# A change to a kernel

A Trainium2 kernel in raw Bass. Each change is traced through the code before it is run; then its result is given, and at the end why.

## The inputs

From the reference program:

~~~python
kernel_name = 'mk_conv_attn_hybrid_d2_conv_nchw384_bd3b13'
~~~

The reference program's inputs, by name, type and shape:

~~~text
x: float32 [8, 384, 32, 32]
L0_conv_norm_w: float32 [384]
L0_conv_in_proj_w: float32 [768, 384]
L0_conv_conv1d_w: float32 [384, 4]
L0_conv_conv1d_b: float32 [384]
L0_conv_x_proj_w: float32 [56, 384]
L0_conv_dt_proj_w: float32 [384, 24]
L0_conv_dt_proj_b: float32 [384]
L0_conv_A_log: float32 [384, 16]
L0_conv_D_param: float32 [384]
L0_conv_out_proj_w: float32 [384, 384]
L0_conv_scale_mod: float32 [1]
L0_conv_dw_w: float32 [384, 3, 3]
L0_conv_dw_b: float32 [384]
L0_conv_res_scale: float32 [1]
L1_attn_Wq: float32 [384, 384]
L1_attn_bq: float32 [384]
L1_attn_Wk: float32 [384, 384]
L1_attn_bk: float32 [384]
L1_attn_Wv: float32 [384, 384]
L1_attn_bv: float32 [384]
L1_attn_Wo: float32 [384, 384]
L1_attn_bo: float32 [384]
L1_ffn_c_fc_1: float32 [1536, 32]
L1_ffn_c_fc_2: float32 [1, 12]
L1_ffn_c_proj_1: float32 [32, 1536]
L1_ffn_c_proj_2: float32 [12, 1]
~~~

## The kernel

This version passes the check below. Parts that the changes do not touch are left out, as marked.

~~~python
from contextlib import ExitStack
import concourse.bass as bass
from concourse import mybir
F32 = mybir.dt.float32
BF16 = mybir.dt.bfloat16
ALU = mybir.AluOpType
ACT = mybir.ActivationFunctionType
AX = mybir.AxisListType.X
NB, C, HH, WW = 8, 384, 32, 32
L = HH * WW
KT = C // 128
HALF = L // 2
NS = 16
NTAP = 4
RANK = 24
NH, DH = 6, 64
QT = L // 128
FF = 1536
NF = FF // 128
KI = 32
WP = WW + 2
UP = L + 2 * (NTAP - 1)
ROWS = 2 * NS * KT
DROWS = NS * KT
VK = KT - 1
VROWS = 2 * NS * VK
(V_NW, V_CB, V_DTB, V_D, V_DWB, V_BQ, V_BK, V_BV, V_BO) = range(9)
V_CW, V_DW, V_A = 9, 13, 22
NV = V_A + NS
GROUPS = []
for _h in range(0, NH, 2):
    for _g in (_h, _h + 1):
        GROUPS += [[(_g, QT - 1, 0)]] + [[(_g, i, 0), (_g, QT - 2 - i, 128 * (i + 1))] for i in range(QT // 2 - 1)]
    GROUPS.append([(_h, QT // 2 - 1, 0), (_h + 1, QT // 2 - 1, HALF)])
NG = len(GROUPS)
NPJ = 20
FGRP = 3
NFG = NF // FGRP
ITEMS = (
    [("step_in", k, 0.5) for k in range(KT)] + [("step_log", 0, 1.0)] + [("step_sum", k, 0.4) for k in range(KT)]
    + [("ln_mean", 0, 0.8), ("ln_var", 0, 0.9), ("ln_scale", 0, 0.9)]
    + [("proj", t, 0.75) for t in range(NPJ)]
    + [x for p in range(NG + 1) for x in (("scores", p, 0.9), ("values", p, 0.9))]
    + [("ctx_t", g, 0.4) for g in range(6)]
    + [("wo", t, 0.75) for t in range(6)]
    + [("ln_mean", 1, 0.8), ("ln_var", 1, 0.9), ("ln_scale", 1, 0.9), ("mlp_in", 0, 1.5)]
    + [x for c in range(2) for x in [("mlp", c * (NFG + 1) + q, 1.6) for q in range(NFG + 1)] + [("mlp_out", c, 0.7)]]
    + [("next_square", 0, 0.8), ("next_mean", 0, 1.0), ("next_norm", 0, 1.0)]
)
def slots():
    total = sum(w for _, _, w in ITEMS)
    out, at = [[] for _ in range(ROWS)], 0.0
    for kind, n, w in ITEMS:
        out[min(ROWS - 1, int(at * ROWS / total))].append((kind, n))
        at += w
    return out
SLOTS = slots()
NEXT = ("next_square", "next_mean", "next_norm")
STEP = ("step_in", "step_log", "step_sum")
ALONE = [(kind, n) for kind, n, _ in ITEMS if kind not in NEXT + STEP]
def beside(r, layer1, more):
    return [(kind, n) for kind, n in SLOTS[r] if kind in STEP or layer1 and (more or kind not in NEXT)]
def hybrid_block(nc, x, chan, scal, k128, k32, w_in, w_x, w_dt, w_out, wq, wk, wv, wo, fc1, fc2, pr1, pr2, kept, out):
    with ExitStack() as ctx:
        def sb(name, shape, dt=F32):
            return ctx.enter_context(nc.sbuf_tensor(name, shape, dt))
        def sem(name):
            return ctx.enter_context(nc.semaphore(name))
        vec = sb("vec", [128, KT, NV])
        consts = sb("consts", [128, 256])
        ident, ones_c = consts[:, 0:128], consts[:, 128:256]
# ... lines 72 to 94 left out
        hb = [sb(f"hb{i}", [128, L]) for i in range(3)]
        b_sb = sb("b_sb", [128, L])
        bc3 = [sb(f"bc3_{d}", [96, L], BF16) for d in range(2)]
        narrow = sb("narrow", [128, L])
        xr = narrow[0:KI, :]
        dtr = [narrow[32:32 + RANK, :], narrow[96:96 + RANK, :]]
        rr = narrow[64:64 + KI, :]
        early = du_f[:, 0, 0:256]
# ... lines 103 to 107 left out
        prob = sb("prob", [128, L])
        pt = sb("pt", [128, L])
        def tiled(area):
            return area[:, 0:KT * L].rearrange("p (k t) -> p k t", k=KT)
# ... lines 112 to 114 left out
        uc_f = tiled(area2)
        xnext, xsq, rstd = tiled(area2), tiled(area1), prob
        gate = du_f
        soft = [[dA[0], dA[1], b_sb], [tiled(area1)[:, k, :] for k in range(KT)]]
        uc = [uc_f, uc_b]
        du = [du_f, uc_b]
        xn1, xn2 = tiled(xn_area), tiled(area1)
        sq_of = [tiled(area0), tiled(area2)]
        lnx_of = [xn1, xn2]
        qT, kT, ctxT = tiled(area0), tiled(area1), tiled(area0)
        vtok = area2[:, :].rearrange("p (j c) -> p j c", j=QT)
        ctxk = xn_area[:, :].rearrange("p (j c) -> p j c", j=QT)
        hid = area0[:, 0:2 * FGRP * HALF].rearrange("p (s f t) -> p s f t", s=2, f=FGRP)
        pB = ctx.enter_context(nc.psum_tensor("pB", [128, L], F32))
        pC = ctx.enter_context(nc.psum_tensor("pC", [128, L], F32))
        pW = ctx.enter_context(nc.psum_tensor("pW", [128, 4, HALF], F32))
        pS = pW[:, 0:2, :].rearrange("p b t -> p (b t)")
        pT = pW[:, 2:4, :].rearrange("p b t -> p (b t)")
        dt_bank = [pB, pC, pS, pT, pS, pT]
        consts_in, prep_act, prep_dve, prep_pe, prep_pool = (
            sem(n) for n in ("consts_in", "prep_act", "prep_dve", "prep_pe", "prep_pool"))
        x_in, xn_in, win_in, out_dma, kept_out, kept_in = (
            sem(n) for n in ("x_in", "xn_in", "win_in", "out_dma", "kept_out", "kept_in"))
        pad_zero, sq_ready, ms_ready, ms_log, rstd_ready, xn_ready, ip_ready, ip_evac = (
            sem(n) for n in ("pad_zero", "sq_ready", "ms_ready", "ms_log", "rstd_ready", "xn_ready", "ip_ready",
                             "ip_evac"))
        dw_step, dwt_ready, dwp_step, sig_ready, loc_ready, xres_ready, cv_step, uc_ready = (
            sem(n) for n in ("dw_step", "dwt_ready", "dwp_step", "sig_ready", "loc_ready", "xres_ready", "cv_step", "uc_ready"))
        xd_ready, xd_evac, split_step, yd_ready = (sem(n) for n in ("xd_ready", "xd_evac", "split_step", "yd_ready"))
        dt_ready, relu_done, sp_abs, sp_exp, sp_ready, delta_ready, du_ready = (
            sem(n) for n in ("dt_ready", "relu_done", "sp_abs", "sp_exp", "sp_ready", "delta_ready", "du_ready"))
# ... lines 146 to 157 left out
        def at(per, b, n):
            v = b * per + n
            return max(v, 0) if isinstance(v, int) else v
        def latest(b):
            return min(b, NB - 1) if isinstance(b, int) else b
        def samples(eng, iteration):
            iteration(0, True, False, True)
            with eng.Fori(1, NB - 1) as b:
                iteration(b, True, True, True)
            iteration(NB - 1, True, True, False)
            iteration(NB, False, True, False)
        def rows():
            return [(r, r // DROWS, r % DROWS // KT, r % KT) for r in range(ROWS)]
        def flow(d, ap):
            return ap if d == 0 else ap[:, ::-1]
        block = ctx.enter_context(nc.Block())
        @block.sync
        def _(sp):
            def load_next(b):
                sp.dma_start(xnext, x[b].rearrange("(k p) t -> p k t", p=128)).then_inc(xn_in, 16)
            sp.dma_start(ip_w, w_in.rearrange("(k p) e -> p k e", p=128)).then_inc(win_in, 16)
            load_next(0)
            for dst, src in ((vec[:, :, :], chan.rearrange("(k p) v -> p k v", p=128)),
# ... lines 181 to 194 left out
                sp.dma_start(dst, src).then_inc(consts_in, 16)
            def iteration(b, layer0, layer1, more):
                if layer0:
                    sp.wait_ge(xa_ready, at(6, b, 0))
# ... lines 199 to 224 left out
        NCONST = 17 * 16
        @block.tensor
        def _(pe):
# ... lines 228 to 236 left out
            def project(bank, w, cols, src, toks, done):
                for k in range(KT):
                    mm = pe.matmul(bank, w[:, k, cols], src[:, k, toks], start=(k == 0), stop=(k == KT - 1))
                mm.then_inc(done, 1)
            def in_project(b, part):
                if part == 0:
                    pe.wait_ge(xn_ready, at(3, b, 3))
                    pe.wait_ge(rstd_ready, at(1, b, 1))
                    pe.wait_ge(win_in, 16 if isinstance(b, int) else at(16, b, 0))
                else:
                    pe.wait_ge(xa_ready, at(6, b, 0))
                for t in range(6 * part, 6 * part + 6):
                    m, c = t // 2, t % 2
                    if t % 6 >= 4:
                        pe.wait_ge(ip_evac, at(12, b, t - 3))
                    elif t >= 6:
                        pe.wait_ge(ip_evac, at(12, b, 6))
                    for k in range(KT):
                        mm = pe.matmul(pW[:, t % 4, :], ip_w[:, k, 128 * m:128 * m + 128],
                                       xnp[:, k, 1 + 16 * c:17 + 16 * c, 1:1 + WW],
                                       start=(k == 0), stop=(k == KT - 1))
                    mm.then_inc(ip_ready, 1)
            def average(bank, src, toks, done):
                for k in range(KT):
                    mm = pe.matmul(bank, ones_c, src[:, k, toks], start=(k == 0), stop=(k == KT - 1))
                mm.then_inc(done, 1)
            def step_size(b, d, k):
                g = KT * d + k
                pe.wait_ge(xd_evac, at(4, b, 2 + 2 * d))
                if g < 2:
                    pe.wait_ge(m2_done, at(ROWS, b, 0))
                    pe.wait_ge(bsb_ready, at(2 * NS, b, 0))
                if g >= 4:
                    pe.wait_ge(relu_done, at(6, b, g - 1))
                    pe.wait_ge(sp_abs, at(6, b, g - 1))
                for c in range(2):
                    mm = pe.matmul(dt_bank[g][:, c * HALF:(c + 1) * HALF], dt_w[d][:, 128 * k:128 * k + 128],
                                   dtr[d][:, c * HALF:(c + 1) * HALF], start=True, stop=True)
                mm.then_inc(dt_ready, 1)
            def spread(b, d, n, bank, row, done):
                for c in range(2):
                    mm = pe.matmul(bank[:, c * HALF:(c + 1) * HALF], sel_bf[0:96, row:row + 1].broadcast_to([96, 128]),
                                   bc3[d][:, c * HALF:(c + 1) * HALF], start=True, stop=True)
                mm.then_inc(done, 1)
            def spread_b(b, d, n):
                if n == 0:
                    pe.wait_ge(split_step, at(10, b, 5 * (d + 1)))
                if d == 0 and n == 0:
                    pe.wait_ge(relu_done, at(6, b, 2))
                    pe.wait_ge(sp_abs, at(6, b, 2))
                else:
                    pe.wait_ge(m1_done, at(VROWS, b, VK * (NS * d + n)))
                spread(b, d, n, pB, n, b_ready)
            def spread_c(b, d, n):
                if d or n:
                    pe.wait_ge(m2_done, at(ROWS, b, DROWS * d + KT * n))
                spread(b, d, n, pC, NS + n, c_ready)
            def item(kind, n, b):
# ... lines 295 to 297 left out
                elif kind == "ln_mean":
                    for c in range(2):
                        if n == 0:
                            pe.wait_ge(xa_ready, at(6, a, 6))
                            pe.wait_ge(relu_done, at(6, latest(b), 6))
                            pe.wait_ge(sp_abs, at(6, latest(b), 6))
                        else:
                            pe.wait_ge(wo_add, at(6, a, 6))
# ... lines 306 to 386 left out
                    def hidden():
                        pe.wait_ge(xr_evac, at(2, a, 2))
                        if g:
                            pe.wait_ge(h_ready, at(2 * NFG, a, g))
                        if q == 0 and c:
                            pe.wait_ge(x2_ready, at(2, a, c))
                        for f in range(FGRP):
                            ft = FGRP * q + f
                            mm = pe.matmul(pW[:, f, :], fc_w[:, 128 * ft:128 * ft + 128], xr[:, toks],
                                           start=True, stop=True)
                        mm.then_inc(fc_ready, 1)
# ... lines 398 to 408 left out
                elif kind == "mlp_out":
# ... lines 410 to 413 left out
                    mm.then_inc(fo_ready, 1)
                elif kind == "next_mean":
                    pe.wait_ge(x2_ready, at(2, b, 0))
                    pe.wait_ge(xd_evac, at(4, b + 1, 0))
                    pe.wait_ge(sq_ready, at(3, b + 1, 3))
                    for c in range(2):
                        average(pW[:, c, :], xsq, slice(c * HALF, (c + 1) * HALF), ms_ready)
            def iteration(b, layer0, layer1, more):
                if layer0:
                    if isinstance(b, int) and b == 0:
                        item("next_mean", 0, -1)
                        in_project(0, 0)
                    in_project(b, 1)
                    pe.wait_ge(ip_evac, at(12, b, 12))
                    for d in range(2):
                        if d == 1:
                            step_size(b, 0, 0)
                            step_size(b, 0, 1)
                        pe.wait_ge(uc_ready, at(6, b, 3 * d + 3))
                        for c in range(2):
                            for k in range(KT):
                                mm = pe.matmul(pW[0:56, 2 * d + c, :], xp_w[:, k, :],
                                               uc[d][:, k, c * HALF:(c + 1) * HALF], start=(k == 0), stop=(k == KT - 1))
                        mm.then_inc(xd_ready, 1)
                if layer0:
                    step_size(b, 0, 2)
                    spread_b(b, 0, 0)
                    for r, d, n, k in rows():
                        for kind, i in beside(r, layer1, more):
                            item(kind, i, b)
                        if k == 1 and r + KT < ROWS:
                            spread_b(b, (r + KT) // DROWS, (n + 1) % NS)
                        if k == 0:
                            spread_c(b, d, n)
                    if more:
                        if not layer1:
                            item("next_mean", 0, b)
                        in_project(b + 1, 0)
# ... lines 452 to 466 left out
        @block.scalar
        def _(act):
            act.wait_ge(consts_in, NCONST)
            act.wait_ge(prep_pool, 3)
            act.activation(vec[:, :, V_A:V_A + NS], vec[:, :, V_A:V_A + NS], ACT.Exp).then_inc(prep_act, 1)
            act.copy(ident_bf[:, :], ident)
            act.copy(causal_bf[:, :], early[:, 0:128])
            act.copy(sel_bf[:, :], early[:, 128:160]).then_inc(prep_act, 1)
            act.wait_ge(prep_dve, 1)
            def soft_abs(b, d, k):
                if d == 0:
                    act.wait_ge(scan_done, at(ROWS, b, 0))
                    act.wait_ge(m1p_done, at(2 * NS, b, 0))
                    act.wait_ge(delta_ready, at(6, b, 0))
                else:
                    act.wait_ge(cv_step, at(24, b, 24))
                act.wait_ge(dt_ready, at(6, b, 3 * d + k + 1))
                act.activation(soft[d][k][:, :], dt_bank[KT * d + k][:, :], ACT.Abs,
                               bias=vec[:, k, V_DTB:V_DTB + 1]).then_inc(sp_abs, 1)
            def soft_exp(b, d, k):
                act.wait_ge(sp_abs, at(6, b, 3 * d + k + 1))
                act.activation(soft[d][k][:, :], soft[d][k][:, :], ACT.Exp, scale=-1.0).then_inc(sp_exp, 1)
            def soft_log(b, d, k):
                act.wait_ge(sp_exp, at(6, b, 3 * d + k + 1))
                act.activation(soft[d][k][:, :], soft[d][k][:, :], ACT.Ln, bias=1.0).then_inc(sp_ready, 1)
            def decay(b, r):
                d, k = r // DROWS, r % KT
                n = r % DROWS // KT
                act.wait_ge(scan_done, at(ROWS, b, r - 1))
                if r % DROWS < KT:
                    act.wait_ge(delta_ready, at(6, b, 3 * d + 3))
                act.activation(dA[r % 2][:, :], delta[d][:, k, :], ACT.Exp,
                               scale=vec[:, k, V_A + n:V_A + n + 1]).then_inc(da_ready, 1)
            def tap(b, j):
                if j == 0:
                    act.wait_ge(xn_ready, at(3, b, 3))
                    act.wait_ge(m1p_done, at(2 * NS, b, 0))
                    act.wait_ge(y_done, at(ROWS, b, 0))
                if j > 2:
                    act.wait_ge(dwp_step, at(8, b, j - 2))
                win = xnp[:, VK, j // 3:j // 3 + HH, j % 3:j % 3 + WW]
                dst = gate[:, VK, :] if j == 0 else hb[j % 2][:, :]
                act.activation(dst.rearrange("p (h w) -> p h w", w=WW), win, ACT.Identity,
                               bias=vec[:, VK, V_DWB:V_DWB + 1] if j == 0 else 0.0,
                               scale=vec[:, VK, V_DW + j:V_DW + j + 1]).then_inc(dwt_ready, 1)
            def copy_u(b):
                for t in range(6):
                    m, c = t // 2, t % 2
                    act.wait_ge(ip_ready, at(12, b, t + 1))
                    act.wait_ge(pad_zero, at(6, b, 6))
                    act.copy(up[:, m, NTAP - 1 + c * HALF:NTAP - 1 + (c + 1) * HALF], pW[:, t % 4, :])\
                        .then_inc(ip_evac, 1)
                    if t >= 3:
                        tap(b, t - 3)
            def copy_b(b, d, n):
                act.wait_ge(b_ready, at(2 * NS, b, NS * d + n + 1))
                act.wait_ge(m1p_done, at(2 * NS, b, NS * d + n))
                if d == 0 and n == 0:
                    act.wait_ge(delta_ready, at(6, b, 3))
                act.copy(b_sb[:, :], pB[:, :]).then_inc(bsb_ready, 1)
            def item(kind, n, b, early):
                a = b - 1
                if kind == "step_in" and not early:
                    soft_abs(b, 1, n)
                    soft_exp(b, 1, n)
                elif kind == "step_log" and early:
                    for k in range(KT):
                        soft_log(b, 1, k)
                elif kind == "ln_var" and early:
                    for c in range(2):
                        if n == 0:
                            act.wait_ge(du_ready, at(6, latest(b), 3))
                        act.wait_ge(ln_xc, at(4, a, 2 * n + c + 1))
                        toks = slice(c * HALF, (c + 1) * HALF)
                        act.activation(sq_of[n][:, :, toks], lnx_of[n][:, :, toks], ACT.Square).then_inc(ln_sq, 1)
                elif kind == "ln_scale" and early:
                    for c in range(2):
                        act.wait_ge(ln_var, at(4, a, 2 * n + c + 1))
                        act.activation(prob[:, c * HALF:(c + 1) * HALF], pW[:, 2 * c + 1, :], ACT.Ln,
                                       bias=eps5).then_inc(ln_log, 1)
                    for c in range(2):
                        act.wait_ge(ln_log, at(4, a, 2 * n + c + 1))
                        act.activation(prob[:, c * HALF:(c + 1) * HALF], prob[:, c * HALF:(c + 1) * HALF], ACT.Exp,
                                       scale=-0.5).then_inc(ln_rs, 1)
                elif kind == "proj" and not early:
                    act.wait_ge(pj_ready, at(NPJ, a, n + 1))
                    act.wait_ge(ln_var, at(4, a, 2))
                    bank = pW[:, n % 4, :]
                    if n < 12:
                        m, c = n % 6 // 2, n % 2
                        toks = slice(c * HALF, (c + 1) * HALF)
                        if n >= 6:
                            act.wait_ge(delta_ready, at(6, latest(b), 6))
                        if n < 6:
                            ev = act.activation(qT[:, m, toks], bank, ACT.Identity, bias=bq_s[:, m:m + 1], scale=0.125)
# ... lines 562 to 566 left out
                elif kind == "values" and early:
                    if n:
                        g = n - 1
                        for half in range(2):
                            act.wait_ge(tr_ready, at(2 * NG, a, 2 * g + half + 1))
                            if g:
                                act.wait_ge(pv_done, at(NG, a, g))
                            act.copy(pt[:, half * HALF:(half + 1) * HALF], pW[:, 2 + half, :]).then_inc(pt_ready, 1)
                    if n < NG:
                        act.wait_ge(nmax_ready, at(NG, a, n + 1))
# ... lines 577 to 588 left out
                elif kind == "ctx_t" and not early:
                    m, c = n // 2, n % 2
                    act.wait_ge(ct_ready, at(6, a, n + 1))
                    act.activation(ctxT[:, m, c * HALF:(c + 1) * HALF], pW[:, n % 4, :], ACT.Identity,
                                   bias=vec[:, m, V_BV:V_BV + 1]).then_inc(ct_evac, 1)
                elif kind == "mlp_in" and not early:
                    for c in range(2):
                        act.wait_ge(xr_ready, at(2, a, c + 1))
                        act.copy(xr[:, c * HALF:(c + 1) * HALF], pW[0:KI, c, :]).then_inc(xr_evac, 1)
                elif kind == "mlp" and not early:
                    c, q = n // (NFG + 1), n % (NFG + 1)
# ... lines 600 to 605 left out
                    else:
                        act.wait_ge(r_done, at(2 * NFG, a, g))
                        act.copy(rr[:, c * HALF:(c + 1) * HALF], pW[0:KI, 3, :]).then_inc(r_evac, 1)
                elif kind == "next_square" and early:
                    act.wait_ge(xn_in, at(16, b + 1, 16))
                    act.wait_ge(xr_ready, at(2, b, 0))
                    act.wait_ge(cv_step, at(24, b + 1, 0))
                    for k in range(KT):
                        act.activation(xsq[:, k, :], xnext[:, k, :], ACT.Square).then_inc(sq_ready, 1)
                elif kind == "next_mean" and not early:
                    act.wait_ge(ms_ready, at(2, b + 1, 2))
                    act.wait_ge(tr_ready, at(2 * NG, b, 0))
                    act.activation(rstd[:, :], pS, ACT.Ln, bias=eps6).then_inc(ms_log, 1)
                    act.wait_ge(ms_log, at(1, b + 1, 1))
                    act.activation(rstd[:, :], rstd[:, :], ACT.Exp, scale=-0.5).then_inc(rstd_ready, 1)
            def iteration(b, layer0, layer1, more):
                if layer0:
                    if isinstance(b, int) and b == 0:
                        item("next_square", 0, -1, True)
                        item("next_mean", 0, -1, False)
                        copy_u(0)
                    for t in range(6, 12):
                        m, c = t // 2 - 3, t % 2
                        act.wait_ge(ip_ready, at(12, b, t + 1))
                        act.wait_ge(yz_ready, at(3, b, 0))
                        act.activation(zs[:, m, c * HALF:(c + 1) * HALF], pW[:, t % 4, :], ACT.Silu).then_inc(ip_evac, 1)
                        tap(b, t - 3)
                    for k in range(KT):
                        if k < VK:
                            act.wait_ge(dw_step, at(9 * VK, b, 8 * VK + k + 1))
                        else:
                            act.wait_ge(dwp_step, at(8, b, 8))
                        act.activation(gate[:, k, :], gate[:, k, :], ACT.Sigmoid).then_inc(sig_ready, 1)
                    for d in range(2):
                        for k in range(KT):
                            act.wait_ge(cv_step, at(24, b, 12 * d + 9 + k + 1))
                            act.activation(uc[d][:, k, :], uc[d][:, k, :], ACT.Silu,
                                           bias=vec[:, k, V_CB:V_CB + 1]).then_inc(uc_ready, 1)
                        act.wait_ge(xd_ready, at(2, b, d + 1))
                        act.wait_ge(dwp_step, at(8, b, 8))
                        act.copy(hb[d][0:32, :], pW[0:32, 2 * d:2 * d + 2, :].rearrange("p b t -> p (b t)"))\
                            .then_inc(xd_evac, 1)
                        act.copy(dtr[d], pW[32:56, 2 * d:2 * d + 2, :].rearrange("p b t -> p (b t)"))\
                            .then_inc(xd_evac, 1)
                        if d == 0:
                            soft_abs(b, 0, 0)
                            soft_abs(b, 0, 1)
                    soft_abs(b, 0, 2)
                    for k in range(KT):
                        soft_exp(b, 0, k)
                    for k in range(KT):
                        soft_log(b, 0, k)
                    copy_b(b, 0, 0)
                    decay(b, 0)
                    for r, d, n, k in rows():
                        for kind, i in beside(r, layer1, more):
                            item(kind, i, b, True)
# ... lines 663 to 668 left out
                    if more:
                        if not layer1:
                            item("next_square", 0, b, True)
                            item("next_mean", 0, b, False)
# ... lines 673 to 679 left out
        def _(dve):
# ... lines 681 to 695 left out
            def relu(b, d, k):
                dve.wait_ge(sp_abs, at(6, b, 3 * d + k + 1))
                if d == 0:
                    dve.wait_ge(da_ready, at(ROWS, b, 0))
                else:
                    dve.wait_ge(kept_out, at(16, b, 16))
                dve.tensor_scalar(delta[d][:, k, :], dt_bank[KT * d + k][:, :], vec[:, k, V_DTB:V_DTB + 1], 0.0,
                                  ALU.add, ALU.max).then_inc(relu_done, 1)
            def soft_sum(b, d, k):
                dve.wait_ge(relu_done, at(6, b, 3 * d + k + 1))
                dve.wait_ge(sp_ready, at(6, b, 3 * d + k + 1))
                dve.tensor_tensor(delta[d][:, k, :], delta[d][:, k, :], soft[d][k][:, :], ALU.add)\
                   .then_inc(delta_ready, 1)
            def times_u(b, d, k):
                dve.wait_ge(delta_ready, at(6, b, 3 * d + k + 1))
                if d == 0:
                    dve.wait_ge(m1_done, at(VROWS, b, 0))
                    dve.wait_ge(m1p_done, at(2 * NS, b, 0))
                    dve.wait_ge(xres_ready, at(3, b, 3))
                else:
                    dve.wait_ge(yd_ready, at(6, b, 6))
                dve.tensor_tensor(du[d][:, k, :], delta[d][:, k, :], uc[d][:, k, :], ALU.mult).then_inc(du_ready, 1)
            def depthwise(b, lo, hi):
                for step in range(lo, hi):
# ... lines 720 to 723 left out
                    if j == 0:
                        dve.wait_ge(xn_ready, at(3, b, k + 1))
                        dve.tensor_scalar(acc, win, w, vec[:, k, V_DWB:V_DWB + 1], ALU.mult, ALU.add)\
                           .then_inc(dw_step, 1)
# ... lines 728 to 731 left out
            def finish(b, t):
                m, c = t // 2, t % 2
                toks = slice(c * HALF, (c + 1) * HALF)
                dve.wait_ge(op_ready, at(6, b, t + 1))
                dve.wait_ge(kept_in, at(16, b, 16))
                dve.wait_ge(out_dma, at(16, b, 0))
                dve.scalar_tensor_tensor(out=xa[:, m, toks], in0=pW[:, t % 4, :], scalar=g_col,
                                         in1=xres[:, m, toks], op0=ALU.mult, op1=ALU.add).then_inc(xa_ready, 1)
            def causal(b, lo, hi):
                for step in range(lo, hi):
                    d, j, k = step // 12, step % 12 // KT, step % KT
                    off = j if d == 0 else 2 * (NTAP - 1) - j
                    src, w = up[:, k, off:off + L], vec[:, k, V_CW + j:V_CW + j + 1]
                    if j == 0:
                        dve.wait_ge(ip_evac, at(12, b, 2 * k + 2))
                        dve.wait_ge(xn_ready, at(3, b, 3))
                        dve.wait_ge(m1_done, at(VROWS, b, 0))
                        dve.wait_ge(m1p_done, at(2 * NS, b, 0))
                        dve.tensor_scalar(uc[d][:, k, :], src, w, None, ALU.mult).then_inc(cv_step, 1)
                    else:
                        dve.wait_ge(cv_step, at(24, b, step - 2))
                        dve.scalar_tensor_tensor(out=uc[d][:, k, :], in0=src, scalar=w, in1=uc[d][:, k, :],
                                                 op0=ALU.mult, op1=ALU.add).then_inc(cv_step, 1)
            def split(b, d):
                low = hb[2][0:32, 0:HALF].bitcast(BF16)
                rest, parts = hb[d][0:32, :], bc3[d]
                dve.wait_ge(xd_evac, at(4, b, 2 * d + 1))
                dve.wait_ge(c_ready, at(2 * NS, b, 0))
                dve.tensor_copy(parts[0:32, :], rest).then_inc(split_step, 1)
                dve.wait_ge(split_step, at(10, b, 5 * d + 1))
                dve.tensor_tensor(rest, rest, parts[0:32, :], ALU.subtract).then_inc(split_step, 1)
                dve.wait_ge(split_step, at(10, b, 5 * d + 2))
                dve.tensor_copy(low, rest).then_inc(split_step, 1)
                dve.wait_ge(split_step, at(10, b, 5 * d + 3))
                dve.tensor_tensor(parts[64:96, :], rest, low, ALU.subtract).then_inc(split_step, 1)
                dve.tensor_copy(parts[32:64, :], low).then_inc(split_step, 1)
            def skip(b, d):
                for k in range(KT):
                    dve.wait_ge(uc_ready, at(6, b, 3 * d + k + 1))
                    dcol = vec[:, k, V_D:V_D + 1]
                    if d == 0:
                        dve.wait_ge(op_ready, at(6, b, 0))
                        dve.tensor_scalar(y[:, k, :], uc[0][:, k, :], dcol, None, ALU.mult).then_inc(yd_ready, 1)
                    else:
                        dve.wait_ge(yd_ready, at(6, b, k + 1))
                        dve.scalar_tensor_tensor(out=y[:, k, :], in0=uc[1][:, k, :], scalar=dcol,
                                                 in1=y[:, k, :], op0=ALU.mult, op1=ALU.add).then_inc(yd_ready, 1)
            def input_row(b, r, n, k, d):
                if k == 0:
                    dve.wait_ge(bsb_ready, at(2 * NS, b, NS * d + n + 1))
                dve.wait_ge(y_done, at(ROWS, b, r - 2))
                if n == 0:
                    dve.wait_ge(du_ready, at(6, b, 3 * d + k + 1))
                    dve.wait_ge(split_step, at(10, b, 10))
                dve.tensor_tensor(hb[r % 3][:, :], du[d][:, k, :], pB[:, :], ALU.mult).then_inc(m1_done, 1)
            def scan_row(b, r, n, k, d):
                dve.wait_ge(da_ready, at(ROWS, b, r + 1))
                if k < VK:
                    dve.wait_ge(m1_done, at(VROWS, b, VK * (NS * d + n) + k + 1))
                else:
                    dve.wait_ge(m1p_done, at(2 * NS, b, NS * d + n + 1))
                buf = hb[r % 3]
                dve.tensor_tensor_scan(flow(d, buf[:, :]), flow(d, dA[r % 2][:, :]), flow(d, buf[:, :]), 0.0,
                                       ALU.mult, ALU.add).then_inc(scan_done, 1)
            def output_row(b, r, n, k, d):
                if k == 0:
                    dve.wait_ge(c_ready, at(2 * NS, b, NS * d + n + 1))
                dve.wait_ge(scan_done, at(ROWS, b, r + 1))
                dve.tensor_tensor(hb[r % 3][:, :], hb[r % 3][:, :], pC[:, :], ALU.mult).then_inc(m2_done, 1)
            def item(kind, n, b, early):
                a = b - 1
                if kind == "step_in" and not early:
                    relu(b, 1, n)
                elif kind == "step_sum" and not early:
                    soft_sum(b, 1, n)
                    times_u(b, 1, n)
                elif kind == "ln_mean" and not early:
                    for c in range(2):
                        toks = slice(c * HALF, (c + 1) * HALF)
                        if n == 0:
                            dve.wait_ge(ip_ready, at(12, latest(b), 12))
                        dve.wait_ge(ln_mean, at(4, a, 2 * n + c + 1))
                        dve.tensor_tensor(lnx_of[n][:, :, toks], xa[:, :, toks],
                                          pW[:, 2 * c:2 * c + 1, :].broadcast_to([128, KT, HALF]),
                                          ALU.subtract).then_inc(ln_xc, 1)
                elif kind == "values" and early and n < NG:
                    dve.wait_ge(s_ready, at(NG, a, n + 1))
                    if n >= 2:
# ... lines 820 to 847 left out
                elif kind == "next_norm" and early:
# ... lines 849 to 855 left out
                    for k in range(KT):
                        dve.scalar_tensor_tensor(out=xnp[:, k, 1:1 + HH, 1:1 + WW],
                                                 in0=xnext[:, k, :].rearrange("p (h w) -> p h w", w=WW),
                                                 scalar=vec[:, k, V_NW:V_NW + 1],
                                                 in1=rstd[:, :].rearrange("p (h w) -> p h w", w=WW),
                                                 op0=ALU.mult, op1=ALU.mult).then_inc(xn_ready, 1)
            def iteration(b, layer0, layer1, more):
                if layer0:
                    if isinstance(b, int) and b == 0:
                        item("next_norm", 0, -1, True)
                    depthwise(b, 0, 12)
                    for t in range(6):
                        if not (isinstance(b, int) and b == 0):
                            finish(b - 1, t)
                        if t < 3:
                            depthwise(b, 12 + 2 * t, 14 + 2 * t)
                        else:
                            causal(b, t - 3, t - 2)
                    causal(b, 3, 24)
                    for k in range(KT):
                        dve.wait_ge(sig_ready, at(3, b, k + 1))
                        acc = gate[:, k, :].rearrange("p (h w) -> p h w", w=WW)
                        dve.scalar_tensor_tensor(out=acc, in0=acc, scalar=rs_col, in1=xnp[:, k, 1:1 + HH, 1:1 + WW],
                                                 op0=ALU.mult, op1=ALU.mult).then_inc(loc_ready, 1)
                    split(b, 0)
                    for k in range(KT):
                        relu(b, 0, k)
                    skip(b, 0)
                    skip(b, 1)
                    split(b, 1)
                    for k in range(KT):
                        soft_sum(b, 0, k)
                    for k in range(KT):
                        times_u(b, 0, k)
                    before = None
                    for r, d, n, k in rows():
                        for kind, i in beside(r, layer1, more):
                            item(kind, i, b, True)
                        if k < VK:
# ... lines 895 to 917 left out
        def _(pool):
            pool.memset(small[0:1, 32:33], 1.0).then_inc(prep_pool, 1)
            pool.memset(narrow[:, :], 0.0).then_inc(prep_pool, 1)
            pool.memset(stat[:, :, :], 0.0).then_inc(prep_pool, 1)
            def item(kind, n, b):
                a = b - 1
                if kind == "ln_scale":
                    for c in range(2):
                        toks = slice(c * HALF, (c + 1) * HALF)
                        pool.wait_ge(ln_rs, at(4, a, 2 * n + c + 1))
                        pool.tensor_tensor(lnx_of[n][:, :, toks], lnx_of[n][:, :, toks],
                                           prob[:, c * HALF:(c + 1) * HALF].unsqueeze(1).broadcast_to([128, KT, HALF]),
                                           ALU.mult).then_inc(ln_xn, 1)
            def iteration(b, layer0, layer1, more):
                if layer0:
                    for j in range(1, 9):
                        pool.wait_ge(dwt_ready, at(9, b, j + 1))
                        pool.wait_ge(dwp_step, at(8, b, j - 1))
                        pool.tensor_tensor(gate[:, VK, :], gate[:, VK, :], hb[j % 2][:, :], ALU.add)\
                            .then_inc(dwp_step, 1)
                    for k in range(KT):
                        pool.wait_ge(loc_ready, at(3, b, k + 1))
                        pool.wait_ge(x_in, at(16, b, 16))
                        pool.tensor_tensor(xres[:, k, :], xres[:, k, :], gate[:, k, :], ALU.add).then_inc(xres_ready, 1)
                    for r, d, n, k in rows():
                        for kind, i in beside(r, layer1, more):
                            item(kind, i, b)
                        if k == 0:
                            last = r + VK
                            if d or n:
                                pool.wait_ge(y_done, at(ROWS, b, r))
                                if n == 0:
                                    pool.wait_ge(du_ready, at(6, b, 6))
                            else:
                                pool.wait_ge(du_ready, at(6, b, KT))
                                pool.wait_ge(split_step, at(10, b, 10))
                                pool.wait_ge(y_done, at(ROWS, b, r))
                            pool.wait_ge(bsb_ready, at(2 * NS, b, NS * d + n + 1))
                            pool.tensor_tensor(hb[last % 3][:, :], du[d][:, VK, :], b_sb[:, :], ALU.mult)\
                                .then_inc(m1p_done, 1)
                        pool.wait_ge(m2_done, at(ROWS, b, r + 1))
                        if r < KT:
                            pool.wait_ge(yd_ready, at(6, b, 6))
                        else:
                            pool.wait_ge(y_done, at(ROWS, b, r - 2))
                        pool.tensor_tensor(y[:, k, :], y[:, k, :], hb[r % 3][:, :], ALU.add).then_inc(y_done, 1)
                else:
                    for kind, i in ALONE:
                        item(kind, i, b)
            samples(pool, iteration)
def constants():
    import numpy as np
# ... lines 970 to 973 left out
    c[0:96, 384:416] = np.tile(np.eye(32), (3, 1))
# ... lines 975 to 981 left out
def kernel(**inputs):
# ... lines 983 to 986 left out
    at = {n[8:]: np.asarray(v) for n, v in inputs.items() if n.startswith("L1_attn_")}
# ... lines 988 to 1008 left out
    for name, a in arrays.items():
        a = np.ascontiguousarray(a)
        feed[f"in_{name}"] = a
        args.append(nc.dram_tensor(f"in_{name}", a.shape, mybir.dt.from_np(a.dtype), kind="ExternalInput").ap())
    out = nc.dram_tensor("out_x", (NB, C, L), F32, kind="ExternalOutput").ap()
    kept = nc.dram_tensor("kept_residual", (C, L), F32, kind="Internal").ap()
# ... lines 1015 to 1018 left out
~~~

## The check

Each version is built for the chip and then run in the instruction-level simulator with its race detector on. The run must end, and the outputs must be finite and agree with the reference within bounds. A version can fail by a data race, a semaphore race, a deadlock, NaN or inf, wrong values, a read of memory that it has not written, or a refusal by the build. The simulator fills memory that was never written with NaN and refuses most reads of bytes that still belong to an earlier tile. The race detector takes semaphore waits and drains, with what follows from them, as order. Queue order serves between TensorE's matmuls and transposes, except in the row-tile case below; on another engine it does not order a compute instruction's write after an earlier compute instruction's read, whatever the distance. It also counts as data races, when nothing orders them, two engines on one PSUM bank and 32-partition quadrant, reads included; two matmuls from different row tiles of one tiling mode into one bank and quadrant; and two Pool instructions in which different Q7 cores both read or both write the same 16 partitions, the cores being counted from each operand's start partition. A wait on an engine's compute instruction covers its earlier compute instructions. Most reads of SBUF or PSUM bytes last written under another tensor's name are refused, padding included.

## Change 1, to the kernel above

~~~diff
--- before.py
+++ after.py
@@ -37,7 +37,7 @@
 FGRP = 3
 NFG = NF // FGRP
 ITEMS = (
-    [("step_in", k, 0.5) for k in range(KT)] + [("step_log", 0, 1.0)] + [("step_sum", k, 0.4) for k in range(KT)]
+    [("step_bc", 0, 0.5)] + [("step_in", k, 0.5) for k in range(KT)] + [("step_log", 0, 1.0)] + [("step_sum", k, 0.4) for k in range(KT)]
     + [("ln_mean", 0, 0.8), ("ln_var", 0, 0.9), ("ln_scale", 0, 0.9)]
     + [("proj", t, 0.75) for t in range(NPJ)]
     + [x for p in range(NG + 1) for x in (("scores", p, 0.9), ("values", p, 0.9))]
@@ -56,7 +56,7 @@
     return out
 SLOTS = slots()
 NEXT = ("next_square", "next_mean", "next_norm")
-STEP = ("step_in", "step_log", "step_sum")
+STEP = ("step_bc", "step_in", "step_log", "step_sum")
 ALONE = [(kind, n) for kind, n, _ in ITEMS if kind not in NEXT + STEP]
 def beside(r, layer1, more):
     return [(kind, n) for kind, n in SLOTS[r] if kind in STEP or layer1 and (more or kind not in NEXT)]
@@ -128,6 +128,7 @@
         pB = ctx.enter_context(nc.psum_tensor("pB", [128, L], F32))
         pC = ctx.enter_context(nc.psum_tensor("pC", [128, L], F32))
         pW = ctx.enter_context(nc.psum_tensor("pW", [128, 4, HALF], F32))
+        bc_raw = [pt[64 * d:64 * d + 32, :] for d in range(2)]
         pS = pW[:, 0:2, :].rearrange("p b t -> p (b t)")
         pT = pW[:, 2:4, :].rearrange("p b t -> p (b t)")
         dt_bank = [pB, pC, pS, pT, pS, pT]
@@ -262,7 +263,7 @@
                 mm.then_inc(done, 1)
             def step_size(b, d, k):
                 g = KT * d + k
-                pe.wait_ge(xd_evac, at(4, b, 2 + 2 * d))
+                pe.wait_ge(xd_evac, at(4, b, (1, 1, 2, 4, 4, 4)[g]))
                 if g < 2:
                     pe.wait_ge(m2_done, at(ROWS, b, 0))
                     pe.wait_ge(bsb_ready, at(2 * NS, b, 0))
@@ -426,17 +427,15 @@
                     in_project(b, 1)
                     pe.wait_ge(ip_evac, at(12, b, 12))
                     for d in range(2):
-                        if d == 1:
-                            step_size(b, 0, 0)
-                            step_size(b, 0, 1)
                         pe.wait_ge(uc_ready, at(6, b, 3 * d + 3))
                         for c in range(2):
                             for k in range(KT):
                                 mm = pe.matmul(pW[0:56, 2 * d + c, :], xp_w[:, k, :],
                                                uc[d][:, k, c * HALF:(c + 1) * HALF], start=(k == 0), stop=(k == KT - 1))
                         mm.then_inc(xd_ready, 1)
-                if layer0:
-                    step_size(b, 0, 2)
+                        if d == 0:
+                            for k in range(KT):
+                                step_size(b, 0, k)
                     spread_b(b, 0, 0)
                     for r, d, n, k in rows():
                         for kind, i in beside(r, layer1, more):
@@ -473,6 +472,10 @@
             act.copy(causal_bf[:, :], early[:, 0:128])
             act.copy(sel_bf[:, :], early[:, 128:160]).then_inc(prep_act, 1)
             act.wait_ge(prep_dve, 1)
+            def narrow_copies(b, d):
+                act.wait_ge(xd_ready, at(2, b, d + 1))
+                act.copy(dtr[d], pW[32:56, 2 * d:2 * d + 2, :].rearrange("p b t -> p (b t)")).then_inc(xd_evac, 1)
+                act.copy(bc_raw[d], pW[0:32, 2 * d:2 * d + 2, :].rearrange("p b t -> p (b t)")).then_inc(xd_evac, 1)
             def soft_abs(b, d, k):
                 if d == 0:
                     act.wait_ge(scan_done, at(ROWS, b, 0))
@@ -526,7 +529,9 @@
                 act.copy(b_sb[:, :], pB[:, :]).then_inc(bsb_ready, 1)
             def item(kind, n, b, early):
                 a = b - 1
-                if kind == "step_in" and not early:
+                if kind == "step_bc" and early:
+                    narrow_copies(b, 1)
+                elif kind == "step_in" and not early:
                     soft_abs(b, 1, n)
                     soft_exp(b, 1, n)
                 elif kind == "step_log" and early:
@@ -540,6 +545,8 @@
                         toks = slice(c * HALF, (c + 1) * HALF)
                         act.activation(sq_of[n][:, :, toks], lnx_of[n][:, :, toks], ACT.Square).then_inc(ln_sq, 1)
                 elif kind == "ln_scale" and early:
+                    if n == 0:
+                        act.wait_ge(split_step, at(10, latest(b), 10))
                     for c in range(2):
                         act.wait_ge(ln_var, at(4, a, 2 * n + c + 1))
                         act.activation(prob[:, c * HALF:(c + 1) * HALF], pW[:, 2 * c + 1, :], ACT.Ln,
@@ -630,27 +637,20 @@
                         act.wait_ge(yz_ready, at(3, b, 0))
                         act.activation(zs[:, m, c * HALF:(c + 1) * HALF], pW[:, t % 4, :], ACT.Silu).then_inc(ip_evac, 1)
                         tap(b, t - 3)
+                    for d in range(2):
+                        for k in range(KT):
+                            act.wait_ge(cv_step, at(24, b, 12 * d + 9 + k + 1))
+                            act.activation(uc[d][:, k, :], uc[d][:, k, :], ACT.Silu,
+                                           bias=vec[:, k, V_CB:V_CB + 1]).then_inc(uc_ready, 1)
+                    narrow_copies(b, 0)
                     for k in range(KT):
                         if k < VK:
                             act.wait_ge(dw_step, at(9 * VK, b, 8 * VK + k + 1))
                         else:
                             act.wait_ge(dwp_step, at(8, b, 8))
                         act.activation(gate[:, k, :], gate[:, k, :], ACT.Sigmoid).then_inc(sig_ready, 1)
-                    for d in range(2):
-                        for k in range(KT):
-                            act.wait_ge(cv_step, at(24, b, 12 * d + 9 + k + 1))
-                            act.activation(uc[d][:, k, :], uc[d][:, k, :], ACT.Silu,
-                                           bias=vec[:, k, V_CB:V_CB + 1]).then_inc(uc_ready, 1)
-                        act.wait_ge(xd_ready, at(2, b, d + 1))
-                        act.wait_ge(dwp_step, at(8, b, 8))
-                        act.copy(hb[d][0:32, :], pW[0:32, 2 * d:2 * d + 2, :].rearrange("p b t -> p (b t)"))\
-                            .then_inc(xd_evac, 1)
-                        act.copy(dtr[d], pW[32:56, 2 * d:2 * d + 2, :].rearrange("p b t -> p (b t)"))\
-                            .then_inc(xd_evac, 1)
-                        if d == 0:
-                            soft_abs(b, 0, 0)
-                            soft_abs(b, 0, 1)
-                    soft_abs(b, 0, 2)
+                    for k in range(KT):
+                        soft_abs(b, 0, k)
                     for k in range(KT):
                         soft_exp(b, 0, k)
                     for k in range(KT):
@@ -753,9 +753,10 @@
                         dve.scalar_tensor_tensor(out=uc[d][:, k, :], in0=src, scalar=w, in1=uc[d][:, k, :],
                                                  op0=ALU.mult, op1=ALU.add).then_inc(cv_step, 1)
             def split(b, d):
-                low = hb[2][0:32, 0:HALF].bitcast(BF16)
-                rest, parts = hb[d][0:32, :], bc3[d]
-                dve.wait_ge(xd_evac, at(4, b, 2 * d + 1))
+                low = prob[64 * d:64 * d + 32, 0:HALF].bitcast(BF16)
+                rest, parts = bc_raw[d], bc3[d]
+                dve.wait_ge(xd_evac, at(4, b, 2 * d + 2))
+                dve.wait_ge(xn_ready, at(3, b, 3))
                 dve.wait_ge(c_ready, at(2 * NS, b, 0))
                 dve.tensor_copy(parts[0:32, :], rest).then_inc(split_step, 1)
                 dve.wait_ge(split_step, at(10, b, 5 * d + 1))
@@ -782,7 +783,6 @@
                 dve.wait_ge(y_done, at(ROWS, b, r - 2))
                 if n == 0:
                     dve.wait_ge(du_ready, at(6, b, 3 * d + k + 1))
-                    dve.wait_ge(split_step, at(10, b, 10))
                 dve.tensor_tensor(hb[r % 3][:, :], du[d][:, k, :], pB[:, :], ALU.mult).then_inc(m1_done, 1)
             def scan_row(b, r, n, k, d):
                 dve.wait_ge(da_ready, at(ROWS, b, r + 1))
@@ -800,7 +800,9 @@
                 dve.tensor_tensor(hb[r % 3][:, :], hb[r % 3][:, :], pC[:, :], ALU.mult).then_inc(m2_done, 1)
             def item(kind, n, b, early):
                 a = b - 1
-                if kind == "step_in" and not early:
+                if kind == "step_bc" and not early:
+                    split(b, 1)
+                elif kind == "step_in" and not early:
                     relu(b, 1, n)
                 elif kind == "step_sum" and not early:
                     soft_sum(b, 1, n)
@@ -872,17 +874,16 @@
                         else:
                             causal(b, t - 3, t - 2)
                     causal(b, 3, 24)
+                    skip(b, 0)
+                    skip(b, 1)
+                    split(b, 0)
                     for k in range(KT):
                         dve.wait_ge(sig_ready, at(3, b, k + 1))
                         acc = gate[:, k, :].rearrange("p (h w) -> p h w", w=WW)
                         dve.scalar_tensor_tensor(out=acc, in0=acc, scalar=rs_col, in1=xnp[:, k, 1:1 + HH, 1:1 + WW],
                                                  op0=ALU.mult, op1=ALU.mult).then_inc(loc_ready, 1)
-                    split(b, 0)
                     for k in range(KT):
                         relu(b, 0, k)
-                    skip(b, 0)
-                    skip(b, 1)
-                    split(b, 1)
                     for k in range(KT):
                         soft_sum(b, 0, k)
                     for k in range(KT):
@@ -950,7 +951,6 @@
                                     pool.wait_ge(du_ready, at(6, b, 6))
                             else:
                                 pool.wait_ge(du_ready, at(6, b, KT))
-                                pool.wait_ge(split_step, at(10, b, 10))
                                 pool.wait_ge(y_done, at(ROWS, b, r))
                             pool.wait_ge(bsb_ready, at(2 * NS, b, NS * d + n + 1))
                             pool.tensor_tensor(hb[last % 3][:, :], du[d][:, VK, :], b_sb[:, :], ALU.mult)\
~~~

### Trace

1. The diff, hunk by hunk.
 - `ITEMS` gains `("step_bc", 0, 0.5)` in front; total weight goes from 102.9 to 103.4 over 96 rows.
 - `STEP` gains `step_bc`, so it runs in every layer0 iteration.
 - `bc_raw` names `pt[0:32]` and `pt[64:96]`.
 - `step_size` waits `xd_evac` by the table (1, 1, 2, 4, 4, 4).
 - PE: all three d=0 step sizes go between the two x projections.
 - ACT: `narrow_copies` writes `dtr[d]`, then `bc_raw[d]`; `step_bc` early calls it for d=1.
 - ACT: `ln_scale` n=0 gains a wait on `split_step`.
 - ACT: the six Silus come first, then `narrow_copies(b, 0)`, sigmoids and three `soft_abs`.
 - DVE: `split` works in `bc_raw[d]` and `prob[64d:64d+32]`, waits `xd_evac` 2d+2 and `xn_ready`.
 - DVE: `input_row` loses its `split_step` wait; `step_bc` late calls `split(b, 1)`; both skips and `split(b, 0)` move forward.
 - Pool loses its `split_step` 10 wait.

2. Slots. The rows per unit of weight are 96/103.4 = 0.928. `step_bc` sits at 0, row 0; `step_in` at 0.46, 0.93 and 1.39, rows 0, 0, 1; `step_log` at 1.86, row 1; `step_sum` at 2.79, 3.16 and 3.53, rows 2, 3, 3; `ln_mean` at 3.90, row 3; `ln_scale` 0 at 5.48, row 5. On each engine `step_bc` precedes `step_in`. PE's branch list is partly left out; no printed PE line needs a `step_bc` branch.

3. `xd_evac` values. For b=0, `narrow_copies(0, 0)` gives 1 after `dtr[0]` and 2 after `bc_raw[0]`. Steps g=0 and 1 write pB and pC and read `dtr[0]`: value 1 suffices. Step g=2 writes pS, banks 0 and 1 of pW, which the `bc_raw[0]` copy reads: value 2 covers it. For g=3 (pT, banks 2 and 3) value 4 covers both d=1 copies. g=4 additionally waits `relu_done` 3 and `sp_abs` 3, which frees pS. Middle sample b=3 shifts every `xd_evac` value by 12. The counts hold.

4. Can the new order deadlock? PE runs x projection d=0 on `uc_ready` 3, then step g=0 on `xd_evac` 1. ACT issues all Silus without needing PE's projection, then `xd_ready` 1, so `xd_evac` reaches 2. PE goes on to d=1 with `uc_ready` 6, already posted. DVE's skips need `uc_ready` 6, then `split(b, 0)` needs `xd_evac` 2. The sigmoids need `dw_step` and `dwp_step`, both fed earlier. `spread_b(b, 0, 0)` needs `split_step` 5, which `split(b, 0)` alone gives, then `relu_done` 2 and `sp_abs` 2. ACT in row 0 waits `xd_ready` 2, which PE issued before that spread. No cycle appears in the printed lines.

5. Does the first ACT write of `bc_raw` race with PE's reads of `pt` from the prior sample's attention? `narrow_copies` waits `xd_ready`, raised by a matmul later on PE than those reads, and a wait covers the engine's earlier instructions. In row 5, `ln_scale` n=0 waits `split_step` at 10·latest(b)+10, so later ACT writes of `pt` and `prob` follow both splits. For b=NB, `latest` is 7 and the value 80 is the final count. Closed.

6. `prob` is also `rstd`. `split` waits `xn_ready` 3b+3, so the `next_norm` reads are finished before `low` is written. In iteration 0 no `ln_scale` runs, and ACT's `next_mean` writes `rstd` at the end. PE's `spread_b` for d=1, n=0 waited `split_step` 10 before the averages that raise `ms_ready`, on which ACT waits. The order follows through PE.

7. Removed `split_step` waits protected `hb[0]`, `hb[1]` and `hb[2]`, where rest and low used to live. Those bytes no longer take part in the split. The taps' use of `hb` by Pool ends before `xres_ready` 3, which `times_u` waits on, and input rows wait `du_ready`. Nothing remains to guard there. `bc3[1]` is rewritten only after `c_ready` at 32b, so earlier spreads have read it.

8. Shapes of the split. `prob[.., 0:HALF]` in F32 is 2048 bytes a partition, 1024 BF16 elements after the bitcast, equal to L. `bc_raw[d]` is [32, 1024] F32. Writers precede readers under the same tensor names. The sizes agree.

9. Start partitions of the split operands. For d=0: `rest` = `pt[0:32]`, `low` = `prob[0:32]`, `parts[0:32]` = `bc3[0][0:32]`; every two-input instruction has both inputs at 0. For d=1: `rest` = `pt[64:96]`, `low` = `prob[64:96]`. The first copy, `dve.tensor_copy(parts[0:32, :], rest)`, has one input, which may differ from the output. The next line is `dve.tensor_tensor(rest, rest, parts[0:32, :], ALU.subtract)`: in0 starts at partition 64 of `pt`, in1 at partition 0 of `bc3_1`, both in SBUF.

10. Is such a pair allowed? The Trainium skill's VectorE page ("VectorE: DVE Perf Modes") says that the compiler back end compares the start partitions of a `tensor_tensor`'s SBUF inputs and refuses the instruction with NCC_IBIR297 when they differ. It also describes such an instruction as one that can hang the engine with a later one. Before the change, `rest` was `hb[d][0:32, :]` for both d, so both inputs started at 0. No line reshapes or moves `bc3[1]` to partition 64 for this read. The fault is in every iteration with layer0.

11. The other two-input instruction, `tensor_tensor(parts[64:96, :], rest, low, ...)`, has both inputs at 64 for d=1; its output may start elsewhere. The ACT copies into `pt[64:96]` from `pW[0:32]` have a single input. `split(b, 1)` is therefore illegal in exactly one instruction.

12. Weighing. Waits, counts and buffer lifetimes hold on the printed lines. The mismatched quadrant, 64 against 0, is static and would be met at the build, before any simulated schedule. A possible hang in hardware ranks behind it. The forecast is that the build refuses the kernel.

Verdict before the run: the build refuses it (chance of passing: 8 in 100).

### Result

The version deadlocked.

~~~text
DeadlockException: Deadlock detected!
simulate(): machine quiescent with 41 timeline(s) still parked — deadlock:
  core 0 I-12143: parked on SemWait { wait: SyncWait { sync_type: semaphore, id: 145, ant_name: Some("m2_done"), wait_mode: sem_ge_imm, wait_value: Some(2), wait_reg: None }, receive_overhead_ns: 8 }
  core 0 I-270: parked on SemWait { wait: SyncWait { sync_type: semaphore, id: 145, ant_name: Some("m2_done"), wait_mode: sem_ge_imm, wait_value: Some(3), wait_reg: None }, receive_overhead_ns: 29 }
  core 0
~~~

## Trying a fix

Two waits on `m2_done` are shown, for 2 and 3, before the message is cut. They match Pool's second row and PE's `spread_c(b, 0, 1)`, likely victims of a stopped DVE. The new weight 0.5 on `step_bc` moves `step_in` 2 to int(1.5 · 96/103.4) = 1, while `step_log` lands at int(2.0 · 96/103.4) = 1. Before, they sat in rows 0 and 1. ACT runs `step_log` in the early pass and `step_in` in the late pass, so `soft_log(b, 1, 2)` waits `sp_exp` 6, which only `soft_exp(b, 1, 2)` raises later on ACT. DVE then starves of `decay`, `sp_abs` or `sp_ready`; which first rests on left-out lines. A repair must put `step_in` 2 in an earlier row than `step_log`. A zero weight does so and restores every old item's row.

~~~diff
--- before.py
+++ after.py
@@ -38,5 +38,5 @@
 NFG = NF // FGRP
 ITEMS = (
-    [("step_bc", 0, 0.5)] + [("step_in", k, 0.5) for k in range(KT)] + [("step_log", 0, 1.0)] + [("step_sum", k, 0.4) for k in range(KT)]
+    [("step_bc", 0, 0.0)] + [("step_in", k, 0.5) for k in range(KT)] + [("step_log", 0, 1.0)] + [("step_sum", k, 0.4) for k in range(KT)]
     + [("ln_mean", 0, 0.8), ("ln_var", 0, 0.9), ("ln_scale", 0, 0.9)]
     + [("proj", t, 0.75) for t in range(NPJ)]
~~~

`step_bc` stays first in row 0, the three `step_in` items return to row 0 and `step_log` stays in row 1, so all `sp_exp` counts precede the logs on ACT. The early `narrow_copies(b, 1)` supplies `xd_evac` 4 before the late `split(b, 1)` and PE's third step size. The remaining risk is a race that the deadlock hid, over `pt`, `prob` or the earlier write of `y`, whose allocation is left out. The printed waits order the first two, so a pass is likely. Chance of passing: 82 in 100.

The patched version passed the check.

The pass bears out the row clash, since only a weight changed; it does not show where DVE stopped, which the try left to left-out lines. The patched version was not run on a chip. "A repair must put `step_in` 2 in an earlier row" is too strong: one row serves if `step_log` runs `not early`, another place to mend. The try's "PE's third step size" is miscounted: the third, g=2, waits for `xd_evac` 2, and the fourth, g=3, is the first to wait for 4. The patch cures, but row 0 now holds `step_bc` and all three `step_in` items.

## Why change 1 failed

The rule is that of one in-order queue: a wait must not stand ahead of the only instruction that can satisfy it. On ACT the early pass of a row is issued before its late pass, so an early item cannot wait on a late item of the same row. The rule comes from the code's two `item` passes; ACT's late call is in left-out lines, but the early call is the first thing in the row's loop body, so the late one follows it. Before the change, the rows protected these lines, with `step_in` 2 in row 0 and `step_log` in row 1. The code decides the cycle. A chip would hang too: the Trainium skill calls ScalarE's queue strict FIFO.

The trace in hindsight. Step 2 computed the deciding numbers, `step_in` rows 0, 0, 1 and `step_log` row 1, and stopped. It compared `step_bc` with `step_in`, never the two kinds now sharing row 1. Step 4 then found no cycle without running ACT's row 1, and step 12 repeated that the waits hold. Reading `elif kind == "step_log" and early:` beside `elif kind == "step_in" and not early:` with those rows shows the order.

Steps 10 to 12 forecast a build refusal from `dve.tensor_tensor(rest, rest, parts[0:32, :], ALU.subtract)` at d=1, whose inputs start at 64 and 0, as step 9 read correctly. The program was built and simulated, and the patched version keeps this instruction and passed. The VectorE page says that the compiler back end refuses such inputs with NCC_IBIR297, so page and result disagree about this build. The possible hang in step 12 does not follow from that page either: its condition needs a later Vector instruction with no wait on this one, and `dve.wait_ge(split_step, at(10, b, 5 * d + 2))` stands directly behind it.

To carry over. When a weighted schedule gains an item, recompute every item's row and, for any producer and consumer now sharing a row on one in-order queue, check which of the early and late passes issues each.
